# A change to a kernel

A Trainium2 kernel in raw Bass for eight cores. Each change is traced through the code before it is run; then its result is given, and at the end why.

## The inputs

From the reference program:

~~~python
kernel_name = 'mk_recurrent_d1_jaxref_2048_3e6a37'
~~~

The reference program's inputs, by name, type and shape, before any split over the cores:

~~~text
L0_attn_x: float32 [8, 2048, 2048]
L0_attn_Wq: float32 [2048, 4096]
L0_attn_Wk: float32 [2048, 1024]
L0_attn_Wv: float32 [2048, 512]
L0_attn_Wo: float32 [2048, 2048]
L0_attn_lq1: float32 [16, 128]
L0_attn_lq2: float32 [16, 128]
L0_attn_lk1: float32 [16, 128]
L0_attn_lk2: float32 [16, 128]
L0_attn_rms_w: float32 [128]
L0_ffn_w_up: float32 [4096, 2048]
L0_ffn_w_down: float32 [2048, 4096]
~~~

## The kernel

This version passes the check below. Parts that the changes do not touch are left out, as marked.

~~~python
import itertools
import numpy as np
import ml_dtypes
import concourse.bass as bass
import concourse.mybir as mybir
from concourse.bass_utils import run_bass_kernel_spmd
from concourse.alu_op_type import AluOpType as AO
from contextlib import ExitStack
F32 = mybir.dt.float32
BF16 = mybir.dt.bfloat16
I8 = mybir.dt.int8
W8 = mybir.dt.float8e4
# ... lines 13 to 67 left out
def build_program():
# ... lines 69 to 101 left out
    with ExitStack() as st:
        sbuf = lambda n, sh, ty: st.enter_context(nc.sbuf_tensor(n, sh, ty))
        sem = lambda n: st.enter_context(nc.semaphore(n))
# ... lines 105 to 115 left out
        h128f_s = sbuf("h128f_s", [128, 128], F32)
# ... lines 117 to 121 left out
        ones_s = sbuf("ones_s", [128, 128], F32)
# ... lines 123 to 134 left out
def _lambda(nc, sem, dve, g):
    loaded, mul, mm, ex, sub, rep = (sem("l_" + n) for n in
                                     ("ld", "mul", "mm", "ex", "sub", "rep"))
    with ExitStack() as ph:
        sb = lambda n, sh: ph.enter_context(nc.sbuf_tensor(n, sh, F32))
        pt = lambda n: ph.enter_context(nc.psum_tensor(n, [128, 512], F32))
# ... lines 141 to 143 left out
        loads = [(g["tri_s"], g["trid"]), (g["h128b_s"], g["h128bd"]),
                 (g["h128f_s"], g["h128fd"]), (g["idn_s"], g["idnd"]),
                 (g["onr"], g["ones_rd"]), (g["onc"], g["ones_cd"]),
                 (g["rms_s"], g["rmswd"]), (g["eps1_s"], g["eps1d"]),
                 (g["ones_s"], g["onesd"]), (g["epsidn_s"], g["epsidnd"]),
                 (g["idf_s"], g["idfd"]), (g["nh128b_s"], g["nh128bd"])] + list(zip(l, g["lqk"]))
        with nc.Block() as blk:
# ... lines 151 to 174 left out
            def _(e):
# ... lines 176 to 179 left out
                e.copy(out=g["neglam"][:, :], in_=p2[:, 0:16]).then_inc(rep, 1)
def _front(nc, sem, dve, g):
    ld = [sem(f"n_ld{i}") for i in range(3)]
    var, sdv, ngd, xnd, tp, xe = (sem("n_" + n) for n in ("var", "sd", "ng", "xn", "tp", "xe"))
    mm, ev, bf, mxd, mt, dgd, rep, qd, cvd = (
        sem("h_" + n) for n in ("mm", "ev", "bf", "mx", "mt", "dg", "rep", "q", "cv"))
# ... lines 186 to 191 left out
    with ExitStack() as ph:
        sb = lambda n, sh, ty=F32: ph.enter_context(nc.sbuf_tensor(n, sh, ty))
        two = lambda n, sh, ty=F32: [sb(f"{n}{i}", sh, ty) for i in range(2)]
        pt = lambda n, sh, ty=F32: ph.enter_context(nc.psum_tensor(n, sh, ty))
        xt = [sb(f"xt{i}", [128, 2048]) for i in range(3)]
        bst, mv, sd, rstd, negmr = (two(n, [128, k]) for n, k in
                                    (("bst", 24), ("mv", 2), ("sd", 1), ("rstd", 1), ("negmr", 1)))
        xnb, xnT = two("xnb", [128, 2048], BF16), two("xnT", [128, 16, 512], BF16)
        W = two("nW", [128, 16, 512])
        mx, diag, rm1 = sb("nmx", [128, 512]), sb("ndiag", [128, 512]), sb("rm1", [128, 4])
        qi, qbf = sb("nqi", [128, 16, 512], I8), two("nqbf", [128, 16, 512], BF16)
# ... lines 203 to 207 left out
        psH = [pt(f"psNH{i}", [128, 512]) for i in range(4)]
        psX, psR = pt("psNX", [128, 512]), pt("psNR", [128, 512])
        with nc.Block() as blk:
# ... lines 211 to 255 left out
            def _(e):
# ... lines 257 to 268 left out
                def hadamard(c):
                    e.wait_ge(xe, 8 * c + 8)
                    for k in range(8):
                        for a in range(2):
                            n = 16 * c + 2 * k + a
                            if n >= 4:
                                e.wait_ge(bf if a else ev, (n - 4) // 2 + 1)
                            for b in range(8):
                                h = g["nh128b_s"] if bin(k & b).count("1") % 2 else g["h128b_s"]
                                op = e.matmul(psH[n % 4][:, :], h[:, :], xnT[c % 2][:, 8 * a + b, :],
                                              start=(b == 0), stop=(b == 7))
                            op.then_inc(mm, 1)
                def scale(c):
                    e.wait_ge(mxd, c + 1)
                    for i in range(4):
                        op = e.transpose(psX[:, i * 128:(i + 1) * 128], mx[:, i * 128:(i + 1) * 128],
# ... lines 285 to 287 left out
                    if c:
                        e.wait_ge(qd, c)
                    e.matmul(psR[:, :], g["ones_s"][:, :], diag[:, :], start=True,
# ... lines 291 to 293 left out
                for c in range(4):
                    hadamard(c)
# ... lines 296 to 298 left out
                for k in range(2):
                    e.wait_ge(col, k + 1)
                    e.matmul(psH[k][0:1, 0:1], g["onc"][:, :], cols[k][:, :],
                             start=True, stop=True).then_inc(wmm, 1)
                for k in range(2):
                    e.wait_ge(rt, k + 1)
                    e.matmul(psH[2 + k][:, 0:1], g["onr"][:, :], rtmp[k][:, :],
                             start=True, stop=True).then_inc(wmm, 1)
                e.wait_ge(rt, 3)
                e.matmul(psX[:, 0:1], g["onr"][:, :], g["combo"][:, :],
                         start=True, stop=True).then_inc(wmm, 1)
            @blk.scalar
            def _(e):
                def evacuate(t):
# ... lines 313 to 316 left out
                    for i in range(2):
                        e.wait_ge(tp, 2 * t + i + 1)
                        e.copy(out=xnT[c % 2][:, 8 * i:8 * i + 8, (t % 4) * 128:(t % 4 + 1) * 128],
# ... lines 320 to 334 left out
                def half(c):
                    if c >= 2:
                        e.wait_ge(qd, c - 1)
                    for k in range(8):
                        e.wait_ge(mm, 16 * c + 2 * k + 1)
                        e.copy(out=W[c % 2][:, k, :], in_=psH[2 * k % 4][:, :]).then_inc(ev, 1)
                def widen(c):
                    e.wait_ge(qd, c + 1)
                    if c >= 2:
                        e.wait_ge(qst[c % 2], 64 * (c // 2))
                    for q in range(4):
                        e.copy(out=qbf[c % 2][:, 4 * q:4 * q + 4, :],
# ... lines 347 to 356 left out
                for k, src in enumerate((psH[2], psH[3], psX)):
                    e.wait_ge(wmm, 3 + k)
                    e.copy(out=rws[k][:, :], in_=src[:, 0:1]).then_inc(wrep, 1)
            @blk.vector
            def _(e):
# ... lines 362 to 388 left out
                def last_stage(c):
                    Wc = W[c % 2]
                    for k in range(8):
                        n = 16 * c + 2 * k + 1
                        e.wait_ge(mm, n + 1)
                        e.wait_ge(ev, 8 * c + k + 1)
                        dve(e, e.tensor_tensor(Wc[:, 8 + k, :], Wc[:, k, :], psH[n % 4][:, :],
                                               AO.subtract))
                        op = e.tensor_tensor(Wc[:, k, :], Wc[:, k, :], psH[n % 4][:, :], AO.add)
# ... lines 398 to 406 left out
                def quantise(c):
                    m1 = g["m1c"][:, 4 * c:4 * c + 4]
                    e.wait_ge(mt, c + 1)
                    dve(e, e.tensor_reduce(m1, psX[:, :].rearrange("p (i c) -> p i c", i=4),
# ... lines 411 to 415 left out
                    for i in range(4):
                        op = e.tensor_scalar(diag[:, i * 128:(i + 1) * 128], g["idf_s"][:, :],
# ... lines 418 to 423 left out
                    for q in range(4):
                        op = e.tensor_tensor(qi[:, 4 * q:4 * q + 4, :], W[c % 2][:, 4 * q:4 * q + 4, :],
                                             psR[:, :].unsqueeze(1).broadcast_to([128, 4, 512]), AO.mult)
                    op.then_inc(qd, 1)
# ... lines 428 to 439 left out
                for k in range(2):
                    e.wait_ge(wmm, k + 1)
                    dve(e, e.tensor_scalar(ws[k][:, :], psH[k][0:1, 0:1], 1.0 / NW_ELEM, 1e-5,
# ... lines 443 to 448 left out
def _project(nc, sem, dve, g):
    tab, mm, ev, vtp, vcp, rope = (
        sem("p_" + n) for n in ("tab", "mm", "ev", "vtp", "vcp", "rope"))
# ... lines 452 to 460 left out
    with ExitStack() as ph:
        sb = lambda n, sh, ty=F32: ph.enter_context(nc.sbuf_tensor(n, sh, ty))
# ... lines 463 to 475 left out
        w8i = [sb(f"w8i{i}", [128, 2, 512], I8) for i in range(2)]
# ... lines 477 to 500 left out
        with nc.Block() as blk:
# ... lines 502 to 578 left out
            def _(e):
                nv = 0
                for gr, tc, kind, h, c, n, r in order():
# ... lines 582 to 586 left out
                    if n >= 4:
                        e.wait_ge(ev, ev_total(n - 3))
# ... lines 589 to 595 left out
                    if kind == "v":
                        e.wait_ge(ev, n + 1)
# ... lines 598 to 604 left out
            def _(e):
# ... lines 606 to 612 left out
                for gr, tc, kind, h, c, n, r in order():
# ... lines 614 to 617 left out
                    if kind == "v":
                        if nv:
                            e.wait_ge(vtp, nv)
                        e.copy(out=vbfb[:, :], in_=psP[n % 4][:, :]).then_inc(ev, 1)
                        for i in range(4):
# ... lines 623 to 625 left out
                            e.copy(out=vstg[i][:, :], in_=psV[i][:, 0:128]).then_inc(vcp, 1)
                            nv += 1
                    else:
# ... lines 629 to 631 left out
                        e.copy(out=Xc[b][:, :], in_=psP[n % 4][:, :])
                        e.copy(out=Xs[b][0:64, :], in_=psP[n % 4][64:128, :])
                        e.copy(out=Xs[b][64:128, :], in_=psP[n % 4][0:64, :]).then_inc(ev, 1)
            @blk.vector
            def _(e):
# ... lines 637 to 647 left out
                for gr, tc, kind, h, c, n, r in order():
# ... lines 649 to 655 left out
                    e.wait_ge(ev, n + 1)
# ... lines 657 to 661 left out
def _attention(nc, sem, dve, attT, g):
# ... lines 663 to 665 left out
    av, ar, sqd, ss, lnd, rsd, atd = (sem("a_" + n) for n in
                                      ("av", "ar", "sq", "ss", "ln", "rs", "at"))
    kT_h, qT_h, v_h, tri_s, idn_s = g["kT_h"], g["qT_h"], g["v_h"], g["tri_s"], g["idn_s"]
    NT, NM, SK = 256, 64, 2
    with ExitStack() as ph:
        sb = lambda n, sh, ty=F32: ph.enter_context(nc.sbuf_tensor(n, sh, ty))
        pt = lambda n, sh, ty=F32: ph.enter_context(nc.psum_tensor(n, sh, ty))
# ... lines 673 to 688 left out
        pieces, first = [], [0]
        for t in range(NT):
            qt = t % 16
            pieces.append([(b, min(8, qt + 1 - b)) for b in range(0, qt + 1, 8)])
            first.append(first[-1] + len(pieces[t]))
        with nc.Block() as blk:
            @blk.sync
            def _(e):
                for h in range(16):
# ... lines 698 to 706 left out
                    if h >= 2:
                        e.wait_ge(en[1], first[16 * (h - 1)])
# ... lines 709 to 711 left out
            def _(e):
                def energies(t):
# ... lines 714 to 719 left out
                    for i, (b, nb) in enumerate(pieces[t]):
                        n = first[t] + i
                        for c in range(2):
                            if n:
                                e.wait_ge(ex[c], n)
                            for b4 in range(0, nb, 4):
                                k = min(4, nb - b4)
                                col = c * T + (b + b4) * 128
                                diag = b + b4 + k == qt + 1
                                op = e.matmul(psE[c][:, b4 * 128:(b4 + k) * 128],
                                              qp[:, c * T + qt * 128:c * T + (qt + 1) * 128],
                                              kp[:, col:col + k * 128], start=True, stop=not diag)
                                if diag:
# ... lines 733 to 735 left out
                def turn(t):
                    for i, (b, nb) in enumerate(pieces[t]):
                        n = first[t] + i
# ... lines 739 to 746 left out
                def values(m, part):
                    gr, nk = m // 16, 4 * (m % 4) + 4
                    lo, hi = nk * part // 3, nk * (part + 1) // 3
                    if part == 0:
                        e.wait_ge(tv, first[4 * m + 4])
# ... lines 752 to 759 left out
                def sumsq(m):
# ... lines 761 to 764 left out
                    e.matmul(psSS[:, :], g["ones_s"][:, :], sqb[m % 2][:, :], start=True, stop=False)
                    e.matmul(psSS[:, :], g["ones_s"][:, :], dz[m % 2][:, :],
# ... lines 767 to 780 left out
            def _(e):
                def first_exp(t):
                    if t >= 4:
                        e.wait_ge(ysd, t - 3)
                    for i, (b, nb) in enumerate(pieces[t]):
                        n = first[t] + i
# ... lines 787 to 792 left out
                def second_exp(t):
                    ks, r = (t % 16 + 1) * 128, t % 4
                    e.wait_ge(dif, t + 1)
                    if t >= 2:
                        e.wait_ge(tp, first[t - 1])
# ... lines 798 to 822 left out
            def _(e):
                def combine(t):
                    h, ks, r = t // 16, (t % 16 + 1) * 128, t % 4
                    one, two, four = slice(r, r + 1), slice(2 * r, 2 * r + 2), 4 * r
                    e0, e1 = eb[0][t % 4], eb[1][t % 3]
                    e.wait_ge(ex[0], first[t + 1])
                    e.wait_ge(ex[1], first[t + 1])
                    z = Za[:, four:four + 2]
                    if len(pieces[t]) == 2:
                        dve(e, e.tensor_add(Zs[:, two], z, Za[:, four + 2:four + 4]))
                        z = Zs[:, two]
                    dve(e, e.reciprocal(R[:, two], z))
# ... lines 835 to 840 left out
                def evacuate(t):
                    m, q = t // 4, t % 4
                    for i, (b, nb) in enumerate(pieces[t]):
                        n = first[t] + i
# ... lines 845 to 873 left out
            def _(e):
                def diagonal(t):
                    qt = t % 16
                    e.wait_ge(ex[0], first[t + 1])
# ... lines 878 to 880 left out
                    m, q, r = t // 4, t % 4, t % 4
                    e.wait_ge(ysd, t + 1)
                    if m >= 2:
                        e.wait_ge(ss, m - 1)
                    e.tensor_scalar(dz[m % 2][:, q * 128:(q + 1) * 128], g["epsidn_s"][:, :],
                                    Z2[:, r:r + 1], Z2[:, r:r + 1],
                                    AO.mult, AO.mult).then_inc(dzd, 1)
                def squares(m):
                    e.wait_ge(ar, m + 1)
                    if m >= 2:
                        e.wait_ge(ss, m - 1)
                    e.tensor_tensor(sqb[m % 2][:, :], araw[m % 2][:, :], araw[m % 2][:, :],
                                    AO.mult).then_inc(sqd, 1)
                for s in range(NT + 14):
                    if s < NT:
                        diagonal(s)
                    if s >= SK + 1 and s - SK - 1 < NT:
                        eps_diagonal(s - SK - 1)
                    m, part = divmod(s - 9, 4)
                    if part == 0 and 0 <= m < NM:
                        squares(m)
def _wo(nc, sem, attT, g):
    mm, ev = sem("o_mm"), sem("o_ev")
    wl = [sem(f"o_wl{i}") for i in range(2)]
    sto = [sem(f"o_st{i}") for i in range(4)]
    wo, s_h = g["wo"], g["s_h"]
    with ExitStack() as ph:
        wos = [ph.enter_context(nc.sbuf_tensor(f"wos{i}", [128, 16, 512], BF16)) for i in range(2)]
        sstg = [ph.enter_context(nc.sbuf_tensor(f"sstg{i}", [128, 512], BF16)) for i in range(4)]
        psS = [ph.enter_context(nc.psum_tensor(f"psS{i}", [128, 512], F32)) for i in range(4)]
        with nc.Block() as blk:
            @blk.gpsimd
            def _(e):
                for ch in range(4):
                    if ch >= 2:
                        e.wait_ge(mm, 16 * (ch - 1))
                    for k in range(0, 16, 4):
                        e.dma_start(out=wos[ch % 2][:, k:k + 4, :],
                                    in_=wo[k * 128:(k + 4) * 128, ch * 512:(ch + 1) * 512]
                                    .rearrange("(k p) c -> p k c", p=128)).then_inc(wl[ch % 2], 16)
            @blk.tensor
            def _(e):
                for ch in range(4):
                    e.wait_ge(wl[ch % 2], 64 * (ch // 2 + 1))
                    for t in range(16):
                        n = 16 * ch + t
                        if n >= 4:
                            e.wait_ge(ev, n - 3)
                        for k in range(16):
                            op = e.matmul(psS[n % 4][:, :],
                                          attT[:, k * T + t * 128:k * T + (t + 1) * 128],
                                          wos[ch % 2][:, k, :], start=(k == 0), stop=(k == 15))
                        op.then_inc(mm, 1)
            @blk.scalar
            def _(e):
                for n in range(64):
                    e.wait_ge(mm, n + 1)
                    if n >= 4:
                        e.wait_ge(sto[n % 4], 16 * (n // 4))
                    e.copy(out=sstg[n % 4][:, :], in_=psS[n % 4][:, :]).then_inc(ev, 1)
            @blk.sync
            def _(e):
                for n in range(64):
                    ch, t = n // 16, n % 16
                    e.wait_ge(ev, n + 1)
                    e.dma_start(out=s_h[t * 128:(t + 1) * 128, ch * 512:(ch + 1) * 512],
                                in_=sstg[n % 4][:, :]).then_inc(sto[n % 4], 16)
                for i in range(4):
                    e.wait_ge(sto[i], 16 * 16)
def _ffn(nc, sem, dve, g):
    xl, rl, sq, mm, hm, ev, qd, cv = (sem("f_" + n) for n in
                                      ("xl", "rl", "sq", "mm", "hm", "ev", "q", "cv"))
    mxd, mt, dgd, rep, bet = (sem("f_" + n) for n in ("mx", "mt", "dg", "rep", "bet"))
    dm, sg, pm, pa = (sem("f_" + n) for n in ("dm", "sg", "pm", "pa"))
    ul = [sem(f"f_ul{i}") for i in range(3)]
    dl = [sem(f"f_dl{i}") for i in range(3)]
    xsl, osl = ([sem(f"f_{n}{i}") for i in range(2)] for n in ("xs", "os"))
    x, out, s_h, xq_h, wu8, wd8 = (g[n] for n in ("x", "out", "s_h", "xq_h", "wu8_h", "wd8_h"))
    NG = 32
    with ExitStack() as ph:
# ... lines 961 to 967 stand in the diff
        rb = [sb(f"rb{i}", [128, 512]) for i in range(2)]
        h2b = [sb(f"h2b{i}", [128, 512]) for i in range(2)]
        mx, diag = sb("fmx", [128, 512]), sb("fdiag", [128, 512])
        mxh = [sb(f"mxh{i}", [128, 512]) for i in range(2)]
        m2, rm2, least = (sb(n, [128, 4]) for n in ("m2", "rm2", "least"))
        beta = [sb(f"beta{i}", [128, 4]) for i in range(2)]
        gb = [sb(f"gb{i}", [128, 512]) for i in range(2)]
        sx = sb("fsx", [128, 4, 512], BF16)
        xo = [sb(f"fxo{i}", [128, 4, 512]) for i in range(2)]
# ... lines 977 to 983 stand in the diff
                     7: [(6, 7), (4, 6), (5, 7), (0, 4), (1, 5), (2, 6), (3, 7)]}.get(r, [])
            plan.append((r, spare[0], []))
            for i, j in pairs:
                plan[-1][2].append((where[i], where[j], spare[0], spare[1]))
                where[i], where[j], spare[0], spare[1] = spare[0], spare[1], where[i], where[j]
        turns = sorted(range(8), key=lambda r: where[r])
        free_at = [max(1, sum(p <= q for p in where)) for q in range(8)]
        with nc.Block() as blk:
            @blk.sync
            def _(e):
                def up_weights(c, o):
                    n = NG * c + o
                    if n >= 3:
                        e.wait_ge(mm, n - 2)
                    e.dma_start(out=upw[n % 3][:, :, :], in_=wu8[:, o, :, :]).then_inc(ul[n % 3], 16)
                def up_first(c):
                    if c:
                        e.wait_ge(mm, NG * c)
                    for q in range(4):
                        e.dma_start(out=xq[:, 4 * q:4 * q + 4, :],
                                    in_=xq_h.rearrange("p (f t) -> p f t", f=16)[
                                        :, 4 * q:4 * q + 4, c * 512:(c + 1) * 512]).then_inc(xl, 16)
                    for o in range(3):
                        up_weights(c, o)
                def down_weights(c, j):
                    n = 16 * c + j
                    if n >= 3:
                        e.wait_ge(dm, 4 * (n - 2))
                    e.dma_start(out=dnw[n % 3][:, :, :],
                                in_=wd8[:, j // 4, (j % 4) * 8:(j % 4 + 1) * 8, :]
                                ).then_inc(dl[n % 3], 16)
                def rows(c, eh):
                    j = 4 * c + eh
                    if j:
                        e.wait_ge(pm, 4 * j)
                    if j >= 2:
                        e.wait_ge(osl[j % 2], 16 * (j // 2))
                    cols = slice(eh * 512, (eh + 1) * 512)
                    toks = slice(c * 512, (c + 1) * 512)
                    e.dma_start(out=sx[:, :, :], in_=s_h[toks, cols].rearrange(
                        "(i p) c -> p i c", p=128)).then_inc(xsl[j % 2], 16)
                    e.dma_start(out=xo[j % 2][:, :, :], in_=x[toks, cols].rearrange(
                        "(i p) c -> p i c", p=128)).then_inc(xsl[j % 2], 16)
                def store(c, eh):
                    j = 4 * c + eh
                    e.wait_ge(pa, 4 * (j + 1))
                    e.dma_start(out=out[c * 512:(c + 1) * 512, eh * 512:(eh + 1) * 512].rearrange(
                        "(i p) c -> p i c", p=128), in_=xo[j % 2][:, :, :]).then_inc(osl[j % 2], 16)
                def down_first(c):
                    for j in range(3):
                        down_weights(c, j)
                    rows(c, 0)
                def down_rest(c):
                    for j in range(3, 16):
                        down_weights(c, j)
                        if j % 4 == 3 and j > 3:
                            store(c, j // 4 - 1)
                            rows(c, j // 4)
                        if j == 12 and c < 2:
                            up_first(c + 2)
                    if c == 2:
                        down_first(3)
                    store(c, 3)
                up_first(0)
                for o in range(3, NG):
                    up_weights(0, o)
                up_first(1)
                for c in range(1, 4):
                    for o in range(3, NG):
                        up_weights(c, o)
                        if o == NG - 2:
                            down_first(c - 1)
                    down_rest(c - 1)
                down_rest(3)
                for i in range(2):
                    e.wait_ge(osl[i], 16 * 8)
            @blk.tensor
            def _(e):
                def hadamard(n):
# ... lines 1063 to 1071 stand in the diff
                    for o in range(NG):
                        n = NG * c + o
                        e.wait_ge(ul[n % 3], 16 * (n // 3 + 1))
                        if n >= 2:
                            e.wait_ge(rl, n - 1)
                        for f in range(16):
# ... lines 1078 to 1089 stand in the diff
                    op.then_inc(mt, 1)
# ... lines 1091 to 1099 stand in the diff
                        e.wait_ge(dl[n % 3], 16 * (n // 3 + 1))
                        if eh == 0:
                            e.wait_ge(cv, 8 * c + 2 * k8 + 2)
                        for i in range(4):
# ... lines 1104 to 1110 stand in the diff
                        if j == 11:
                            between[0]()
# ... lines 1113 to 1120 stand in the diff
                down(3, (lambda: None, lambda: None))
            @blk.scalar
            def _(e):
                def leave(n):
                    e.wait_ge(hm, n + 1)
                    if n % 4 == 0 and n >= NG:
                        e.wait_ge(qd, 8 * (n // NG - 1) + free_at[n % NG // 4])
                    e.copy(out=W[:, n % NG, :], in_=psH[n % 2][:, :]).then_inc(ev, 1)
                def convert(c, r):
# ... lines 1130 to 1136 stand in the diff
                        e.wait_ge(mm, n + 1)
# ... lines 1138 to 1151 stand in the diff
                        i = m % 4
                        e.wait_ge(dm, 16 * (m // 4) + 12 + i + 1)
                        if m % 16 == 0:
                            e.wait_ge(bet, c + 1)
                        if m >= 2:
                            e.wait_ge(pa, m - 1)
                        e.activation(gb[m % 2][:, :], psD[i][:, :], AF.Silu,
                                     scale=beta[c % 2][:, i:i + 1]).then_inc(sg, 1)
                for c in range(4):
                    up(c)
                    if c:
                        gate(c - 1)
                for r in range(8):
                    convert(3, r)
                gate(3)
            @blk.vector
            def _(e):
                def inner(r, by):
                    a, t = W[:, 4 * r:4 * r + 4, :], W[:, 4 * by:4 * by + 4, :]
                    pa_, pt_ = (v.rearrange("p (i two) c -> p i two c", two=2) for v in (a, t))
                    e.tensor_tensor(pt_[:, :, 0, :], pa_[:, :, 0, :], pa_[:, :, 1, :], AO.add)
                    dve(e, e.tensor_tensor(pt_[:, :, 1, :], pa_[:, :, 0, :], pa_[:, :, 1, :],
                                           AO.subtract))
                    e.tensor_tensor(a[:, 0:2, :], t[:, 0:2, :], t[:, 2:4, :], AO.add)
                    dve(e, e.tensor_tensor(a[:, 2:4, :], t[:, 0:2, :], t[:, 2:4, :], AO.subtract))
                def outer(i, j, k, l):
                    a, b, p, m = (W[:, 4 * q:4 * q + 4, :] for q in (i, j, k, l))
                    e.tensor_tensor(p, a, b, AO.add)
                    dve(e, e.tensor_tensor(m, a, b, AO.subtract))
                reg = [W[:, 4 * q:4 * q + 4, :] for q in where]
                for c in range(4):
                    for r, by, pairs in plan:
                        e.wait_ge(ev, NG * c + 4 * r + 4)
                        inner(r, by)
                        for quad in pairs:
                            outer(*quad)
                    for r in range(8):
                        op = e.tensor_reduce(W[:, 4 * spare[r // 4] + r % 4, :],
                                             reg[r].rearrange("p t c -> p c t"), axis=AX, op=AO.max,
                                             apply_absolute_value=True)
                    dve(e, op)
                    for k in range(2):
                        op = e.tensor_reduce(mxh[k][:, :], W[:, 4 * spare[k]:4 * spare[k] + 4, :]
                                             .rearrange("p t c -> p c t"), axis=AX, op=AO.max)
                    dve(e, op)
                    m1, thr = g["m1c"][:, 4 * c:4 * c + 4], least[:, :]
                    dve(e, e.reciprocal(thr, m1))
                    dve(e, e.tensor_scalar(thr, thr, g["rwsu"][:, :], None, AO.mult))
                    dve(e, e.scalar_tensor_tensor(thr, thr, 64e-5 * 127.0 ** 2 * 2048.0, thr,
                                                  AO.mult, AO.mult))
                    if c:
                        e.wait_ge(mt, c)
                    e.tensor_tensor(mx[:, :], mxh[0][:, :], mxh[1][:, :], AO.max).then_inc(mxd, 1)
                    e.wait_ge(mt, c + 1)
                    dve(e, e.tensor_reduce(m2[:, :], psX[:, :].rearrange("p (i c) -> p i c", i=4),
                                           axis=AX, op=AO.max))
                    dve(e, e.tensor_tensor(m2[:, :], m2[:, :], thr, AO.max))
                    dve(e, e.reciprocal(rm2[:, :], m2[:, :]))
                    if c:
                        e.wait_ge(rep, c)
                    for i in range(4):
                        op = e.tensor_scalar(diag[:, i * 128:(i + 1) * 128], g["idf_s"][:, :],
                                             rm2[:, i:i + 1], 127.0, AO.mult, AO.mult)
                    op.then_inc(dgd, 1)
                    bt = beta[c % 2][:, :]
                    if c >= 2:
                        e.wait_ge(sg, 16 * (c - 1))
                    dve(e, e.tensor_tensor(bt, m1, m1, AO.mult))
                    dve(e, e.tensor_tensor(bt, bt, m2[:, :], AO.mult))
                    e.tensor_scalar(bt, bt, g["combo_s"][:, :], None, AO.mult).then_inc(bet, 1)
                    e.wait_ge(rep, c + 1)
                    if c:
# ... lines 1224 to 1230 stand in the diff
                for m in range(64):
                    j, i = m // 4, m % 4
                    e.wait_ge(sg, m + 1)
                    if i == 0:
                        e.wait_ge(xsl[j % 2], 32 * (j // 2 + 1))
                    e.tensor_tensor(gb[m % 2][:, :], gb[m % 2][:, :], sx[:, i, :],
                                    AO.mult).then_inc(pm, 1)
                    e.wait_ge(pm, m + 1)
                    e.tensor_tensor(xo[j % 2][:, i, :], gb[m % 2][:, :], xo[j % 2][:, i, :],
                                    AO.add).then_inc(pa, 1)
def _prep_inputs(L0_attn_x, L0_attn_Wq, L0_attn_Wk, L0_attn_Wv, L0_attn_Wo,
                 L0_attn_lq1, L0_attn_lq2, L0_attn_lk1, L0_attn_lk2,
                 L0_attn_rms_w, L0_ffn_w_up, L0_ffn_w_down):
    cons = _host_consts()
    f32 = np.float32
    wq = np.ascontiguousarray(np.asarray(L0_attn_Wq, dtype=f32)[:, _perm_cols(H)])
    wk = np.ascontiguousarray(np.asarray(L0_attn_Wk, dtype=f32)[:, _perm_cols(KVH)])
    wv = np.ascontiguousarray(np.asarray(L0_attn_Wv, dtype=f32))
    wo = np.ascontiguousarray(np.asarray(L0_attn_Wo, dtype=f32))
    wupT = np.ascontiguousarray(np.asarray(L0_ffn_w_up, dtype=f32).T)
    wdnT = np.ascontiguousarray(np.asarray(L0_ffn_w_down, dtype=f32).T)
    base = {
        "wq": wq, "wk": wk, "wv": wv, "wo": wo, "wupT": wupT, "wdnT": wdnT,
        "lq1": np.ascontiguousarray(np.asarray(L0_attn_lq1, dtype=f32).T),
        "lq2": np.ascontiguousarray(np.asarray(L0_attn_lq2, dtype=f32).T),
        "lk1": np.ascontiguousarray(np.asarray(L0_attn_lk1, dtype=f32).T),
        "lk2": np.ascontiguousarray(np.asarray(L0_attn_lk2, dtype=f32).T),
        "rmsw": np.ascontiguousarray(np.asarray(L0_attn_rms_w, dtype=f32).reshape(128, 1)),
        "c_lo": cons["c_lo"], "s_lo": cons["s_lo"],
        "c_hi": cons["c_hi"], "s_hi": cons["s_hi"],
        "trid": cons["tri"], "h128bd": cons["h128b"], "nh128bd": cons["nh128b"], "h128fd": cons["h128f"],
        "idnd": cons["idn"], "ones_rd": cons["ones_r"], "ones_cd": cons["ones_c"],
        "eps1d": np.full((128, 1), 1e-5, dtype=f32),
        "onesd": cons["ones"], "epsidnd": cons["epsidn"],
        "idfd": np.eye(128, dtype=f32),
    }
    xs = np.asarray(L0_attn_x, dtype=f32)
    in_maps = []
    for b in range(8):
        m = dict(base)
        m["x"] = np.ascontiguousarray(xs[b])
        in_maps.append(m)
    return in_maps
def kernel(L0_attn_x, L0_attn_Wq, L0_attn_Wk, L0_attn_Wv, L0_attn_Wo,
           L0_attn_lq1, L0_attn_lq2, L0_attn_lk1, L0_attn_lk2,
           L0_attn_rms_w, L0_ffn_w_up, L0_ffn_w_down):
    in_maps = _prep_inputs(L0_attn_x, L0_attn_Wq, L0_attn_Wk, L0_attn_Wv, L0_attn_Wo,
                           L0_attn_lq1, L0_attn_lq2, L0_attn_lk1, L0_attn_lk2,
                           L0_attn_rms_w, L0_ffn_w_up, L0_ffn_w_down)
    nc = build_program()
    res = run_bass_kernel_spmd(nc, in_maps, core_ids=list(range(8)))
    return np.stack([res.results[b]["out"] for b in range(8)], axis=0)
~~~

## The check

Each version is built for the chip and then run in the instruction-level simulator with its race detector on. The run must end, and the outputs must be finite and agree with the reference within bounds. A version can fail by a data race, a semaphore race, a deadlock, NaN or inf, wrong values, a read of memory that it has not written, or a refusal by the build. The simulator fills memory that was never written with NaN and refuses most reads of bytes that still belong to an earlier tile. The race detector takes semaphore waits and drains, with what follows from them, as order. Queue order serves between TensorE's matmuls and transposes, except in the row-tile case below; on another engine it does not order a compute instruction's write after an earlier compute instruction's read, whatever the distance. It also counts as data races, when nothing orders them, two engines on one PSUM bank and 32-partition quadrant, reads included; two matmuls from different row tiles of one tiling mode into one bank and quadrant; and two Pool instructions in which different Q7 cores both read or both write the same 16 partitions, the cores being counted from each operand's start partition. A wait on an engine's compute instruction covers its earlier compute instructions. Most reads of SBUF or PSUM bytes last written under another tensor's name are refused, padding included.

## Change 1, to the kernel above

~~~diff
--- before.py
+++ after.py
@@ -961,7 +961,8 @@
         sb = lambda n, sh, ty=F32: ph.enter_context(nc.sbuf_tensor(n, sh, ty))
         pt = lambda n, sh, ty=F32: ph.enter_context(nc.psum_tensor(n, sh, ty))
         W = sb("fW", [128, 40, 512])
-        K2, K2i = sb("K2", [128, 32, 512], BF16), sb("K2i", [128, 32, 512], I8)
+        early = sb("K2", [128, 16, 512])
+        K2, K2i = early[:, :, :].bitcast(BF16), sb("K2i", [128, 32, 512], I8)
         xq = sb("fxq", [128, 16, 512], BF16)
         upw = [sb(f"upw{i}", [128, 16, 128], W8) for i in range(3)]
         dnw = [sb(f"dnw{i}", [128, 8, 512], W8) for i in range(3)]
@@ -977,7 +978,8 @@
         psU = [pt(f"psU{i}", [128, 512]) for i in range(2)]
         psH = [pt(f"psHf{i}", [128, 512]) for i in range(2)]
         psD = [pt(f"psD{i}", [128, 512]) for i in range(4)]
-        psX, psR = psU[0], psH[1]
+        psX = psH[0]
+        psR = [psD[0], psH[1], psH[1], psH[1]]
         plan, where, spare = [], list(range(8)), [8, 9]
         for r in range(8):
             pairs = {1: [(0, 1)], 3: [(2, 3), (0, 2), (1, 3)], 5: [(4, 5)],
@@ -1063,9 +1065,10 @@
                     e.wait_ge(sq, n + 1)
                     if n >= 2:
                         e.wait_ge(ev, n - 1)
-                    if n % NG == 1 and n > NG:
+                    if n % NG == 1 and n > 2 * NG:
                         e.wait_ge(qd, 8 * (n // NG))
-                    e.matmul(psH[n % 2][:, :], g["h128f_s"][:, :], h2b[n % 2][:, :],
+                    h2 = early[:, n - NG, :] if NG <= n < NG + 16 else h2b[n % 2][:, :]
+                    e.matmul(psH[n % 2][:, :], g["h128f_s"][:, :], h2,
                              start=True, stop=True).then_inc(hm, 1)
                 def up(c):
                     e.wait_ge(xl, 64 * (c + 1))
@@ -1078,12 +1081,18 @@
                             op = e.matmul(psU[n % 2][:, :], upw[n % 3][:, f, :], xq[:, f, :],
                                           start=(f == 0), stop=(f == 15))
                         op.then_inc(mm, 1)
-                        if o:
+                        if c == 1 and o < 16:
+                            if o == 15:
+                                turn_max(0)
+                                spread_scale(0)
+                                for k in range(15):
+                                    hadamard(NG + k)
+                        elif o:
                             hadamard(n - 1)
                     hadamard(NG * c + NG - 1)
                 def turn_max(c):
                     e.wait_ge(mxd, c + 1)
-                    e.wait_ge(rl, NG * (c + 1))
+                    e.wait_ge(ev, NG * (c + 1))
                     for i in range(4):
                         op = e.transpose(psX[:, i * 128:(i + 1) * 128], mx[:, i * 128:(i + 1) * 128],
                                          g["idf_s"][:, :])
@@ -1091,9 +1100,11 @@
                 def spread_scale(c):
                     e.wait_ge(dgd, c + 1)
                     e.wait_ge(ev, NG * (c + 1))
-                    e.matmul(psR[:, :], g["ones_s"][:, :], diag[:, :], start=True,
+                    e.matmul(psR[c][:, :], g["ones_s"][:, :], diag[:, :], start=True,
                              stop=True).then_inc(rep, 1)
                 def down(c, between):
+                    if c == 0:
+                        e.wait_ge(qd, 8)
                     for j in range(16):
                         eh, k8 = j // 4, j % 4
                         n = 16 * c + j
@@ -1104,7 +1115,8 @@
                             if k8 == 0 and 4 * c + eh:
                                 e.wait_ge(sg, 4 * (4 * c + eh - 1) + i + 1)
                             for k in range(8):
-                                op = e.matmul(psD[i][:, :], K2[:, 8 * k8 + k, i * 128:(i + 1) * 128],
+                                op = e.matmul(psD[i][:, :], K2[:, 4 * k8 + k // 2, (k % 2) * 512 + i * 128:
+                                                     (k % 2) * 512 + (i + 1) * 128],
                                               dnw[n % 3][:, k, :], start=(k8 == 0 and k == 0),
                                               stop=(k8 == 3 and k == 7))
                             op.then_inc(dm, 1)
@@ -1113,8 +1125,6 @@
                         if j == 13:
                             between[1]()
                 up(0)
-                turn_max(0)
-                spread_scale(0)
                 for c in range(1, 4):
                     up(c)
                     down(c - 1, (lambda: turn_max(c), lambda: spread_scale(c)))
@@ -1130,7 +1140,9 @@
                     e.wait_ge(qd, 8 * c + turns.index(r) + 1)
                     if c:
                         e.wait_ge(dm, 64 * c)
-                    e.copy(out=K2[:, 4 * r:4 * r + 4, :], in_=K2i[:, 4 * r:4 * r + 4, :]).then_inc(cv, 1)
+                    e.copy(out=K2[:, 2 * r:2 * r + 2, :],
+                           in_=K2i[:, 4 * r:4 * r + 4, :].rearrange("p (i two) c -> p i (two c)", two=2)
+                           ).then_inc(cv, 1)
                 def up(c):
                     for o in range(NG):
                         n = NG * c + o
@@ -1138,14 +1150,24 @@
                         if n >= 2:
                             e.wait_ge(sq, n - 1)
                         e.activation(rb[n % 2][:, :], psU[n % 2][:, :], AF.Relu).then_inc(rl, 1)
-                        if o:
-                            leave(n - 1)
+                        if c == 1 and o < 16:
+                            h2 = early[:, o, :]
+                        else:
+                            h2 = h2b[n % 2][:, :]
+                            if c == 1 and o == 16:
+                                for k in range(15):
+                                    leave(NG + k)
+                            if o:
+                                leave(n - 1)
+                            if n >= 2:
+                                e.wait_ge(hm, n - 1)
                         e.wait_ge(rl, n + 1)
-                        if n >= 2:
-                            e.wait_ge(hm, n - 1)
-                        e.activation(h2b[n % 2][:, :], rb[n % 2][:, :], AF.Square).then_inc(sq, 1)
-                        if c and 1 <= o <= 8:
-                            convert(c - 1, o - 1)
+                        e.activation(h2, rb[n % 2][:, :], AF.Square).then_inc(sq, 1)
+                        first = 18 if c == 1 else 1
+                        if c and first <= o < first + 8:
+                            if c == 1 and o == first:
+                                e.wait_ge(hm, NG + 16)
+                            convert(c - 1, o - first)
                     leave(NG * c + NG - 1)
                 def gate(c):
                     for m in range(16 * c, 16 * c + 16):
@@ -1224,7 +1246,7 @@
                         e.wait_ge(cv, 8 * c)
                     for r in turns:
                         e.tensor_tensor(K2i[:, 4 * r:4 * r + 4, :], reg[r],
-                                        psR[:, :].unsqueeze(1).broadcast_to([128, 4, 512]),
+                                        psR[c][:, :].unsqueeze(1).broadcast_to([128, 4, 512]),
                                         AO.mult).then_inc(qd, 1)
             @blk.gpsimd
             def _(e):
~~~

### Trace

1. The diff, hunk by hunk.
 - Allocation: `K2` BF16 [128,32,512] becomes `early` F32 [128,16,512] under the same name "K2". `K2` is now its BF16 bitcast, [128,16,1024].
 - PSUM: `psX` moves from `psU[0]` to `psH[0]`. `psR` becomes a list by chunk: `psD[0]` for chunk 0, `psH[1]` for the rest.
 - TensorE `hadamard`: the `qd` wait is limited to `n > 2 * NG`. The moving operand is `early[:, n - NG, :]` for n = 32 to 47.
 - TensorE `up`: in chunk 1 the hadamards of o < 16 are held back. At o = 15, `turn_max(0)`, `spread_scale(0)` and 15 hadamards run. `turn_max` now waits on `ev`, not `rl`.
 - `spread_scale` uses `psR[c]`. `down(0)` first waits for `qd` 8.
 - `down`: `K2` indices follow the new shape.
 - The calls of `turn_max(0)` and `spread_scale(0)` after `up(0)` are removed.
 - ScalarE `convert`: output and input are reshaped to two blocks of 1024.
 - ScalarE `up`: in chunk 1, squares of o < 16 go to `early`, leaves 32 to 46 wait for o = 16, and `convert` starts at o = 18.
 - VectorE: the quantise step reads `psR[c]`.

2. Space and shape. The old `K2` took 32 · 512 · 2 = 32768 bytes per partition, and `early` takes 16 · 512 · 4 = 32768. There is no growth. Block b = 8·k8 + k sits at row b // 2 = 4·k8 + k // 2 and column (k % 2)·512, as `down` reads it. For k8 = 3, k = 7 that is row 15, columns 512 to 1023, inside the view. `convert` writes rows 2r and 2r + 1 from K2i blocks 4r to 4r + 3, with both sides [128,2,1024]. The layouts agree. The F32 moving operand matches the F32 `h128f_s`.

3. Is `psH[0]` free for the transposes of `turn_max(0)`? It waits for `ev` 32. `leave(31)`, the last call of ScalarE's `up(0)`, makes that count, and TensorE's `hadamard(31)` at the end of its own `up(0)` feeds it. So every chunk 0 read of `psH` is complete. VectorE's `mxd` needs only `ev` 32 as well, so `turn_max(0)` can go ahead.

4. Does a later hadamard overwrite `psH[0]` while VectorE reduces it? `spread_scale(c)` waits on `dgd` c + 1. VectorE raises `dgd` after its reduce of `psX`, through `m2` and `rm2`. TensorE reaches `hadamard(32)` only past that wait, so the bank is released. `psR[0]` = `psD[0]` is next written in `down(0)`, which waits for `qd` 8. That closes on `if c == 0: e.wait_ge(qd, 8)`. For c ≥ 1 the broadcast is in `psH[1]`, whose next writer has n % 32 = 1 and n > 64 and keeps its `qd` wait.

5. ScalarE, chunk 1, first trips. At o = 0, n = 32, it waits for `mm` 33 and `sq` 31, applies Relu into `rb[0]` and then squares into `early[:, 0, :]`, with no leave. Trips o = 1 to 15 are the same. Relu of n = 47 needs `mm` 48, and its square brings `sq` to 48. Across these sixteen trips `ev` stays at 32, because the only increment of `ev` here is in `leave`: `e.copy(out=W[:, n % NG, :], in_=psH[n % 2][:, :]).then_inc(ev, 1)`. The removed `hm` wait does no harm on these trips, since each square has its own row of `early`.

6. TensorE, chunk 1, trips 0 to 15. Each does its 16 matmuls and increments `mm`, and at o = 15 `mm` reaches 48. The wait `rl` n − 1 is met, since the Relus do not depend on the hadamards. Then, still inside trip 15, `turn_max(0)` and `spread_scale(0)` run (steps 3 and 4), followed by `for k in range(15): hadamard(NG + k)`.

7. That loop by hand, with `if n >= 2: e.wait_ge(ev, n - 1)`:
 - k = 0, n = 32: `sq` 33 and `ev` 31. Both are met; it writes `psH[0]` and `hm` becomes 33.
 - k = 1, n = 33: `sq` 34 and `ev` 32. Both are met; it writes `psH[1]` and `hm` becomes 34. The `qd` wait is skipped, as 33 is not above 64.
 - k = 2, n = 34: `sq` 35 is met, but `ev` 33 is needed. That is the completion of `leave(32)`.

8. When does ScalarE issue `leave(32)`? The first leaves of chunk 1 are in `if c == 1 and o == 16: for k in range(15): leave(NG + k)`. They stand in trip o = 16, n = 48, after that trip's Relu. The trip opens with `e.wait_ge(mm, n + 1)`, which is `mm` 49. So `leave(32)` requires `mm` 49.

9. Who makes `mm` 49? Only `op.then_inc(mm, 1)` in TensorE's `up`, for n = 48, trip o = 16. TensorE issues it after trip 15, whose hadamard loop is stopped at n = 34 on `ev` 33. The Trainium skill lets TensorE pull weight loads ahead, but its matmuls start and complete in program order, so the n = 48 matmuls cannot pass the waiting one. The chain is closed: TensorE waits for `ev` 33, ScalarE holds it behind `mm` 49, and TensorE holds that behind `ev` 33.

10. Could another engine break the cycle? SyncE may load `upw` for n = 48 to 50 with `mm` at 48, but it increments `ul` only. VectorE finishes the chunk 0 quantise, raises `qd` to 8, then waits at `ev` 36 for chunk 1. The `qd` wait in `leave(32)` would be met, but it is not reached. `gate(0)` comes after all of ScalarE's `up(1)`. Nothing else increments `ev` or `mm` in this phase.

11. Remaining places. `convert(0, …)` overwrites `early` at o = 18 after `hm` 32 + 16 = 48, meaning `hadamard(47)` has finished reading row 15. The count fits. At n = 48 the square into `h2b[0]` waits for `hm` 47, while the last `h2b[0]` reader was `hadamard(30)`. Both are sound, though execution does not get that far.

12. Weighing. The accesses up to the stop are ordered, and no printed operand calls for a refusal. Two `psH` banks hold hadamards 32 and 33, and the third needs an evacuation that ScalarE places behind an up-projection TensorE has yet to issue. The cycle uses fixed counts and holds on every schedule. The forecast is a deadlock in chunk 1 of `_ffn`, with TensorE at `ev` 33 and ScalarE at `mm` 49.

Verdict before the run: it deadlocks (chance of passing: 3 in 100).

### Result

The version deadlocked.

~~~text
DeadlockException: Deadlock detected!
simulate(): machine quiescent with 5 timeline(s) still parked — deadlock:
  Core 0: ACT waits for PE, PE waits for ACT.
  Core 0: ACT is stuck at I-32835 (EventSemaphore, just before kernel.py:1152): f_mm (Sem192) is 48 and must be >= 49. PE I-28615 (Matmult, kernel.py:1081) would add 1, but comes 55 instructions after I-28560, where PE is stuck; 79 more instructions would add to it.
  Core 0: PE is stuck at I-28560 (EventSemaphore, just before kernel.py:1071): f_ev (Sem194) is 32 and must be >= 33. ACT I-32840 (TensorCopy, kernel.py:1138) would add 1, but comes 5 instructions after I-32835, where ACT is stuck; 95 more instructions would add to it.
  Core 0: PL is stuck at I-34373 (EventSemaphore, just before kernel.py:1258): f_sg (Sem203) is 0 and must be >= 1. ACT I-33022 (Activation, kernel.py:1180) would add 1, but comes 187 instructions after I-32835, where ACT is stuck; 63 more instructions would add to it.
  Core 0: SP is stuck at I-27200 (EventSemaphore, just before kernel.py:1000): f_mm (Sem192) is 48 and must be >= 49. PE I-28615 (Matmult, kernel.py:1081) would add 1, but comes 55 instructions after I-28560, where PE is stuck; 79 more instructions would add to it.
  Core 0: DVE is stuck at I-33952 (EventSemaphore, just before kernel.py:1194): f_ev (Sem194) is 32 and must be >= 36. ACT I-32840 (TensorCopy, kernel.py:1138) would add 1, but comes 5 instructions after I-32835, where ACT is stuck; 95 more instructions would add to it.
~~~

## Trying a fix

Steps 7 to 9 found it: ACT lacks f_mm 49, PE lacks f_ev 33. Leaves 32 to 46 must precede trip 16's wait. Also, hadamard(33) dropped its qd 8 wait, which ordered quantise's seventh read (W position 8) before chunk 1's first inner write; VectorE must wait itself.

~~~diff
--- before.py
+++ after.py
@@ -1155,7 +1155,4 @@
                         else:
                             h2 = h2b[n % 2][:, :]
-                            if c == 1 and o == 16:
-                                for k in range(15):
-                                    leave(NG + k)
                             if o:
                                 leave(n - 1)
@@ -1164,4 +1161,7 @@
                         e.wait_ge(rl, n + 1)
                         e.activation(h2, rb[n % 2][:, :], AF.Square).then_inc(sq, 1)
+                        if c == 1 and o == 15:
+                            for k in range(15):
+                                leave(NG + k)
                         first = 18 if c == 1 else 1
                         if c and first <= o < first + 8:
@@ -1203,4 +1203,6 @@
                 reg = [W[:, 4 * q:4 * q + 4, :] for q in where]
                 for c in range(4):
+                    if c:
+                        e.wait_ge(qd, 8 * c)
                     for r, by, pairs in plan:
                         e.wait_ge(ev, NG * c + 4 * r + 4)
~~~

After square 47, sq is 48 and mm 48 is reachable, so PE's hadamards 32 to 46 and ACT's leaves alternate over two banks. PE then issues n = 48 and hadamard(47), which feeds leave(47). The new qd wait needs only VectorE's own finished quantise and adds no cycle. The remaining risk is a race in left-out lines or in the bitcast view of K2, since execution never reached convert; the printed counts all close. Chance of passing: 86 in 100.

The patched version passed the check.

The run confirms the patched version in the simulator; it was not run on a chip. The patch cures the deadlock. "Leaves 32 to 46 must precede trip 16's wait" is false: TensorE's held-back block could instead follow the n = 48 matmuls in trip 16. "VectorE must wait itself" is false too: `hadamard(33)` could keep its wait for `qd` 8, since `spread_scale(0)`, the last thing that the chunk 0 quantise needs from TensorE, comes before it. The `qd` hunk, not tested alone, is not proven. For c of 2 and 3 it repeats order that `hadamard` still gives.

## Why change 1 failed

The code decides it: each queue issues in order, so two waits each placed ahead of the other's increment never end. In the base each trip ran `hadamard(n - 1)` and `leave(n - 1)`, so the lag stayed at one.

The `qd` rule is separate: VectorE's queue order does not order its write after its own earlier read, so a wait or a drain must, directly or through other engines. Before the change, `hadamard(33)` passed that order on through `ev` 36. As for the deadlock, a chip would hang on the same semaphores.

The trace in hindsight. The forecast was right, and by the real cause. Steps 7 to 9 decided it, and they hold. Step 10's account of VectorE and of the `upw` loads is borne out by the DVE and SP lines. Step 4 treats the narrowed `qd` wait only as protection of the broadcast bank; the same wait also ordered VectorE's reuse of `W`, which lies past the stop. The `psH`, `psD[0]` and `early` accesses of steps 3, 4 and 11 that lie past the stop are supported by the patched version's run, in the simulator only.

To carry over. When one engine's work is batched ahead of its next producer step, find the first wait inside the batch that the buffer count forces, and check that the partner issues that release before waiting for the producer step. When a wait is narrowed, list every access that it ordered, not only the one it names.
